# A change to a kernel

A Trainium2 kernel in raw Bass. Each change is traced through the code before it is run; then its result is given, and at the end why.

## The inputs

From the reference program:

~~~python
kernel_name = 'mk_prb_d1_jaxref_r8_3587d5'
~~~

The reference program's inputs, by name, type and shape:

~~~text
L0_attn_x: float32 [8, 1024, 128]
L0_attn_Wq: float32 [6, 128, 128]
L0_attn_bq: float32 [6, 128]
L0_attn_Wk: float32 [6, 128, 128]
L0_attn_bk: float32 [6, 128]
L0_attn_Wv: float32 [6, 128, 128]
L0_attn_bv: float32 [6, 128]
L0_attn_Wo: float32 [6, 128, 128]
L0_attn_bo: float32 [6, 128]
L0_attn_omega: float32 [6, 8, 8]
L0_attn_g1: float32 [6, 128]
L0_attn_be1: float32 [6, 128]
L0_attn_W1: float32 [6, 128, 512]
L0_attn_bf1: float32 [6, 512]
L0_attn_W2: float32 [6, 512, 128]
L0_attn_bf2: float32 [6, 128]
L0_attn_g2: float32 [6, 128]
L0_attn_be2: float32 [6, 128]
L0_ffn_weight_q: int8 [128, 128]
L0_ffn_weight_scale: float32 [128]
L0_ffn_bias: float32 [128]
~~~

## The kernel

This version passes the check below. Parts that the changes do not touch are left out, as marked.

~~~python
import concourse.bass as bass
from concourse import mybir
from contextlib import ExitStack
F32 = mybir.dt.float32
BF16 = mybir.dt.bfloat16
I8 = mybir.dt.int8
I32 = mybir.dt.int32
ALU = mybir.AluOpType
ACT = mybir.ActivationFunctionType
AX_X = mybir.AxisListType.X
P = 128
L = 6
H = 16
D = 8
M = 8
FE = 2 * M
NG = 2
CH = 4
T = CH * P
HC = P // 2
NH = 2 * CH
NB = 16
U = L * NB
D1 = D + 1
FF = 512
FB = FF // P
LN_EPS = 1e-5
ATT_EPS = 1e-6
Q_EPS = 1e-6
HEAD_SCALE = D ** -0.25
SQ_SCALE = (0.5 * D ** -0.5) ** 0.5
ROUND = 12582912.0
# ... lines 33 to 42 left out
V_BQ, V_BK, V_G1, V_BE1, V_G2, V_BE2, V_BF1 = 0, 1, 2, 3, 4, 5, 6
V_OM = V_BF1 + FB
NV = V_OM + M
R_BV, R_G1, R_BE1, R_BF2, R_G2, R_BE2, R_BON = range(7)
NR = 7
W_Q, W_K, W_V, W_O, W_1, W_2 = 0, P, 2 * P, 3 * P, 4 * P, 4 * P + FF
# ... lines 49 to 55 stand in the diff
    with ExitStack() as ctx:
        def sb(name, shape, dt=F32):
            return ctx.enter_context(nc.sbuf_tensor(name, shape, dt))
        def sem(name):
            return ctx.enter_context(nc.semaphore(name))
        cst = sb("cst", [P, C_ALL])
# ... lines 62 to 67 stand in the diff
        wi8 = sb("wi8", [P, P // 4], I32)
        wi = sb("wi", [P, P], BF16)
        x_tok = sb("x_tok", [P, NB, T])
        x_dim = sb("x_dim", [P, NB, T])
        xin = sb("xin", [P, 2, T])
        z0 = sb("z0", [P, T])
        qk = sb("qk", [P, 2, T])
        sq = sb("sq", [P, 2, T])
# ... lines 76 to 78 left out
        vbd = sb("vbd", [P, 2, CH, H, 2 * D1])
        pw = sb("pw", [P, 2, 4, T])
        cum = sb("cum", [P, 2, NH, 4 * D1])
        st = sb("st", [P, NH, NG, 8 * D1])
        rden = sb("rden", [P, 2, 2, 2 * H])
        a_tok = sb("a_tok", [P, 2, 2, P])
# ... lines 85 to 94 stand in the diff
        hs = sb("hs", [P, T])
        xs = sb("xs", [P, T])
# ... lines 97 to 113 stand in the diff
            attended den_ready rden_ready att_ready att_transposed adim_stored
# ... lines 115 to 122 stand in the diff
                self.eng = eng
            def wait(self, name, u, per, k):
                if u >= 0:
                    self.eng.wait_ge(s[name], per * u + k)
            def wait_state(self, u, k):
                if u >= 0:
                    self.eng.wait_ge(s["state_added"], (2 * NH - 1) * (u // 2) + NH * (u % 2) + k)
        def state_adds(u):
            return NH - u % 2
        class Step:
# ... lines 133 to 158 stand in the diff
            sp.dma_start(cst[:, :], const).then_inc(s["const_loaded"], 16)
# ... lines 160 to 165 stand in the diff
            load_x(0)
            load_x(1)
            def load_layer(l):
# ... lines 169 to 171 left out
                sp.dma_start(w[:, i, W_V:W_V + P], Wv[l, :, :]).then_inc(s["weights_loaded"], 16)
                sp.dma_start(r[:, i, :, :].rearrange("p a b -> p (a b)"), rows[l, :, :].to_broadcast([P, NR * P]))\
                    .then_inc(s["weights_loaded"], 16)
                sp.dma_start(w[:, i, W_O:W_O + P], Wo[l, :, :]).then_inc(s["weights_loaded"], 16)
# ... lines 176 to 215 stand in the diff
                    name, per, k = freed[before[0]]
                    ck.wait(name, before[1], per, k)
                return bank_of[what, u]
# ... lines 219 to 229 left out
            def logits(f, half):
# ... lines 231 to 252 left out
            def values_in(f):
                to = bank("v", f)
                for n in range(CH):
                    last = mm(to[:, n * P:(n + 1) * P], x_dim[:, f % NB, n * P:(n + 1) * P], weights(f, W_V),
                              start=True, stop=True)
                last.then_inc(s["v_projected"], 1)
            def transpose_keys(f, g):
                ck.wait("features_ready", f, 4, 2 * g + 2)
                to = bank(("kt0", "kt1")[g], f)
                for n in range(CH):
                    last = pe.transpose(to[:, n * P:(n + 1) * P], feat[:, f % 2, 1, g, n * P:(n + 1) * P], ident)
                last.then_inc(s["k_transposed"], 1)
# ... lines 265 to 319 left out
            def transpose_att(a):
                ck.wait("att_ready", a, 2, 2)
                to = bank("att", a)[:, :].rearrange("p (m n c i) -> p m n c i", m=2, n=2, c=2)
                for m in range(2):
                    for cp in range(2):
                        last = pe.transpose(to[:, m, :, cp, :], a_tok[:, m, cp, :], ident)
                last.then_inc(s["att_transposed"], 1)
            def project_out(b):
                ck.wait("adim_stored", b, 1, 1)
                to = bank("wo", b)
                for n in range(CH):
                    last = mm(to[:, n * P:(n + 1) * P], a_dim[:, n * P:(n + 1) * P], weights(b, W_O), start=True, stop=True)
                last.then_inc(s["o_projected"], 1)
            def transpose_z(what, u, z, ready, done):
                ck.wait(ready, u, 1, 1)
                to = bank(what, u)
                for n in range(CH):
                    last = pe.transpose(to[:, n * P:(n + 1) * P], z[:, n * P:(n + 1) * P], ident)
                last.then_inc(s[done], 1)
            def hidden(b, k):
                if k == 0:
                    ck.wait("h1_dim_ready", b, 1, 1)
                mm(bank(("h0", "h1", "h2", "h3")[k], b)[:, :], weights(b, W_1 + k * P), h1_dim[:, :], start=True, stop=True)\
                    .then_inc(s["hidden_ready"], 1)
            def feed_down(c, half):
# ... lines 345 to 347 left out
                to = bank_of["ff", c]
                for n in (2 * half, 2 * half + 1):
                    for k in range(FB):
                        last = mm(to[:, n * P:(n + 1) * P], relu[:, k, n * P:(n + 1) * P], weights(c, W_2 + k * P),
# ... lines 352 to 358 stand in the diff
                    project_out(g.b)
                if g.f is not None:
# ... lines 361 to 363 left out
                    scores(g.a, 1)
                    keys_values(g.a)
# ... lines 366 to 415 stand in the diff
                ck.wait("projected", f, 2, j + 1)
                ck.wait("logits_ready", f - 1, 4, 4)
                act.activation(qk[:, j, :], bank_of["qk"[j], f][:, :], ACT.Identity, bias=vec[:, l, V_BQ + j:V_BQ + j + 1])\
# ... lines 419 to 429 left out
            def mask_queries(f, g):
                ck.wait("features_ready", f, 4, 2 * g + 2)
                ck.wait("scores_ready", f - 1, 8, 8)
                for e in range(2):
                    act.activation(qm[:, g, e, :], feat[:, f % 2, 0, g, :], ACT.Copy, scale=cst[:, C_EVEN + e:C_EVEN + e + 1])\
                        .then_inc(s["q_masked"], 1)
            def store_keys(f, g):
# ... lines 437 to 463 stand in the diff
                    act.activation(x_dim[:, g.c % NB, :], bank_of["z2", g.c][:, :], ACT.Identity, bias=vec[:, l, V_BE2:V_BE2 + 1],
                                   scale=vec[:, l, V_G2:V_G2 + 1]).then_inc(s["xdim_stored"], 1)
                if g.pre is not None:
                    ck.wait("z0_transposed", g.pre, 1, 1)
                    act.activation(x_dim[:, g.pre, :], bank_of["x0", g.pre][:, :], ACT.Copy).then_inc(s["x0_dim"], 1)
                if g.a is not None:
# ... lines 470 to 489 stand in the diff
                                vec[:, l, V_OM:V_OM + M].unsqueeze(1).to_broadcast([P, 8, M]), ALU.mult).then_inc(s["om_ready"], 1)
            v.tensor_copy(wi[:, :], wi8[:, :].bitcast(I8)).then_inc(s["wi_ready"], 1)
            dve.wait_ge(s["vbd_set"], 1)
# ... lines 493 to 495 left out
            def norm_stats(src, i, wait_stats, s_stats, s_mv):
                for n in range(CH):
                    v.bn_stats(stats[:, i, n, :], src[:, n * P:(n + 1) * P]).then_inc(s[s_stats], 1)
                wait_stats()
                v.memset(spare[:, :], 0.0)
                for n in range(CH):
                    v.bn_aggr(mv[:, i, n, :], stats[:, i, n, :]).then_inc(s[s_mv], 1)
            def normalise(dst, src, i, signal):
                for n in range(CH):
                    last = v.tensor_scalar(dst[:, n * P:(n + 1) * P], src[:, n * P:(n + 1) * P], mv[:, i, n, 0:1],
                                           rstd[:, i, n:n + 1], ALU.subtract, ALU.mult)
                last.then_inc(s[signal], 1)
# ... lines 508 to 534 left out
            def divide(a, m):
                ck.wait("attended", a, 2, m + 1)
                acc = B[:, 0:2 * H * D1].rearrange("p (h k) -> p h k", k=D1)
                v.tensor_scalar(rden[:, m, 0, :], acc[:, :, D], ATT_EPS, None, ALU.add).then_inc(s["den_ready"], 1)
                ck.wait("den_ready", a, 2, m + 1)
                v.reciprocal(rden[:, m, 1, :], rden[:, m, 0, :]).then_inc(s["rden_ready"], 1)
                ck.wait("rden_ready", a, 2, m + 1)
# ... lines 542 to 659 stand in the diff
                return t.rearrange("p (n d) -> p n d", n=CH)
            def inv_std(i, signal_add, signal, wait_added):
                g_.tensor_tensor(vep[:, i, :], mv[:, i, :, 1], eps4, ALU.add).then_inc(s[signal_add], 1)
                wait_added()
                g_.tensor_tensor(rstd[:, i, :], vep[:, i, :], pow4, ALU.pow).then_inc(s[signal], 1)
            def normalise(dst, src, i, signal):
                for n in range(CH):
# ... lines 667 to 672 stand in the diff
                    pool.wait_ge(s["weights_loaded"], 16 * LOADS * (l + 1))
                    g_.tensor_tensor(r[:, l % 2, R_BE1, :], r[:, l % 2, R_BE1, :], r[:, l % 2, R_BF2, :], ALU.add)\
                        .then_inc(s["rows_summed"], 1)
# ... lines 676 to 697 stand in the diff
                    g_.tensor_tensor(by_chunk(hs[:, :]), by_chunk(z1[:, :]), r[:, l % 2, R_G1, :].unsqueeze(1).to_broadcast(chunks),
                                     ALU.mult).then_inc(s["h1_scaled"], 1)
                    ck.wait("h1_scaled", g.b, 1, 1)
# ... lines 701 to 745 stand in the diff
    c[:, C_ID:C_ID + P] = np.eye(P)
    c[:, C_CAUSAL:C_CAUSAL + HC] = (p[:, None] % HC <= p[None, :HC]) / FE
    head = np.arange(8 * D1) // D1
    c[:, C_STATE:C_STATE + 8 * D1] = (p[:, None] // FE == head[None, :]) / FE
# ... lines 750 to 759 left out
def kernel(**inputs):
# ... lines 761 to 763 left out
    given = {n[8:]: np.asarray(a) for n, a in inputs.items() if n.startswith("L0_attn_")}
    arrays = {f"in_{n}": np.ascontiguousarray(given[n]) for n in ["x", "Wq", "Wk", "Wv", "Wo", "W1", "W2"]}
# ... lines 766 to 769 left out
    arrays["in_vectors"] = np.ascontiguousarray(np.concatenate(
        [given["bq"][:, q_cols, None], given["bk"][:, k_cols, None]] + [given[n][:, :, None] for n in ["g1", "be1", "g2", "be2"]]
        + [given["bf1"].reshape(L, FB, P).transpose(0, 2, 1), np.tile(given["omega"], (1, H, 1))], axis=2))
    bo_next = np.concatenate([given["bo"][1:], np.zeros_like(given["bo"][:1])])
# ... lines 774 to 779 stand in the diff
    arrays["const_table"] = constants(np)
    nc = bacc.Bacc("TRN2", target_bir_lowering=False, num_devices=1)
    args = [nc.dram_tensor(n, a.shape, mybir.dt.from_np(a.dtype), kind="ExternalInput").ap() for n, a in arrays.items()]
    out = nc.dram_tensor("result", arrays["in_x"].shape, F32, kind="ExternalOutput").ap()
# ... lines 784 to 786 left out
~~~

## The check

Each version is built for the chip and then run in the instruction-level simulator with its race detector on. The run must end, and the outputs must be finite and agree with the reference within bounds. A version can fail by a data race, a semaphore race, a deadlock, NaN or inf, wrong values, a read of memory that it has not written, or a refusal by the build. The simulator fills memory that was never written with NaN and refuses most reads of bytes that still belong to an earlier tile.

## Change 1, to the kernel above

~~~diff
--- before.py
+++ after.py
@@ -49,7 +49,7 @@
 W_ALL = 4 * P + 2 * FF
 LOADS = 7
 Q_HEADS = (0, 8, 4, 12)
-def build(nc, x, Wq, Wk, Wv, Wo, W1, W2, vectors, rows, bo_first, wq_t, wscale, bias, const, out):
+def build(nc, x, Wq, Wk, Wv, Wo, W1, W2, vectors, rows, bo_first, be2_last, wq_t, wscale, bias, const, out):
     x_v = x.rearrange("b (k n p) d -> (b k) p n d", n=CH, p=P)
     out_v = out.rearrange("b (k n p) d -> (b k) p n d", n=CH, p=P)
     W2_v = W2.rearrange("l (f p) n -> l p f n", p=P)
@@ -62,6 +62,7 @@
         w = sb("w", [P, 2, W_ALL])
         r = sb("r", [P, 2, NR, P])
         bo0 = sb("bo0", [P, P])
+        q_rows = sb("q_rows", [P, 3, P])
         vec = sb("vec", [P, L, NV])
         b_sq = sb("b_sq", [P, L, 2])
         om = sb("om", [P, L, 64])
@@ -85,10 +86,10 @@
         a_dim = sb("a_dim", [P, T])
         t1 = sb("t1", [P, T])
         t2 = sb("t2", [P, T])
-        stats = sb("stats", [P, 3, CH, 6])
-        mv = sb("mv", [P, 3, CH, 2])
-        vep = sb("vep", [P, 3, CH])
-        rstd = sb("rstd", [P, 3, CH])
+        stats = sb("stats", [P, 4, CH, 6])
+        mv = sb("mv", [P, 4, CH, 2])
+        vep = sb("vep", [P, 4, CH])
+        rstd = sb("rstd", [P, 4, CH])
         spare = sb("spare", [P, 1])
         z1 = sb("z1", [P, T])
         z2 = sb("z2", [P, T])
@@ -97,17 +98,19 @@
         h1 = sb("h1", [P, 2, T])
         h1_dim = sb("h1_dim", [P, T])
         relu = sb("relu", [P, FB, T])
-        q_rows = r[:, 0, 0:2, :]
-        z, tb = z1, t2
-        qT = sq[:, 0, 0:T // 2].bitcast(BF16)
-        biased = h1_dim
-        amax = sb("amax", [P, 2, 3, CH])
-        x_last = pw[:, 0, :, :]
+        xe = sb("xe", [P, T])
+        ze = sb("ze", [P, T])
+        qe = sb("qe", [P, 2, T])
+        amax = sb("amax", [P, 3, CH])
+        qT = sb("qT", [P, T], BF16)
+        acc = qe[:, 1, :]
+        res = sb("res", [P, 2, T])
+        back = xin
         X = ctx.enter_context(nc.psum_tensor("X", [P, 4, 512], F32))
         B = ctx.enter_context(nc.psum_tensor("B", [P, 512], F32))
         G = [ctx.enter_context(nc.psum_tensor(f"G{i}", [P, 512], F32)) for i in range(3)]
         ident = cst[:, C_ID:C_ID + P]
-        names = """const_loaded rows_loaded weights_loaded rows_summed om_ready bsq_ready vbd_set cum_set
+        names = """const_loaded q_rows_summed weights_loaded rows_summed om_ready bsq_ready vbd_set cum_set
             x_loaded0 x_loaded1 stats0 mv0 vep0 rstd0 z0_ready z0_transposed x0_dim x0_tok
             projected operands_ready logits_half logits_ready features_ready q_masked v_projected v_stored
             k_transposed ktok_stored scores_ready pw_ready kv_ready state_added state_ready
@@ -115,8 +118,8 @@
             o_projected t1_ready stats1 mv1 vep1 rstd1 z1_ready z1_transposed h1_scaled h1_ready h1_dim_ready
             hidden_ready relu_ready ff_down t2_ready stats2 mv2 vep2 rstd2 z2_ready z2_transposed
             x_scaled x_stored xdim_stored
-            f_loaded0 f_loaded1 f_loaded2 f_loaded3 f_stats f_mv f_vep f_rstd f_z f_amax f_scale f_inv f_mul f_low f_q f_transposed
-            f_qT f_acc f_mm f_xsum f_bias f_out stored0 stored1 wi_ready""".split()
+            xe_loaded e_stats e_mv e_vep e_rstd ze_ready amax_ready e_scale e_inverse e_scaled e_rounded e_ready
+            e_transposed qT_ready e_product e_rescaled x_shifted e_summed e_stored back_loaded out_stored wi_ready""".split()
         s = {n: sem(n) for n in names}
         class Clock:
             def __init__(self, eng):
@@ -133,26 +136,29 @@
             def __init__(self, i):
                 def unit(lag, end=U):
                     return i + lag if 0 <= i + lag < end else None
+                self.i = i
                 self.pre, self.f, self.a, self.b, self.c = unit(2, NB), unit(1), unit(0), unit(-1), unit(-2)
+                self.more = self.c is not None and self.c < U - NB
+            def quant(self, k):
+                e, off = divmod(self.i - 2 - k, 5)
+                return e if off == 0 and 0 <= e < NB else None
         steps = [Step(i) for i in range(-2, U + 2)]
         freed = {"wo": ("t1_ready", 1, 1), "q": ("operands_ready", 4, 2), "k": ("operands_ready", 4, 4),
                  "ff": ("t2_ready", 1, 1), "v": ("v_stored", 2, 2), "kt0": ("ktok_stored", 2, 1),
                  "kt1": ("ktok_stored", 2, 2), "z1": ("h1_dim_ready", 1, 1), "h0": ("relu_ready", 4, 1),
                  "h1": ("relu_ready", 4, 2), "h2": ("relu_ready", 4, 3), "h3": ("relu_ready", 4, 4),
-                 "z2": ("xdim_stored", 1, 1), "x0": ("x0_dim", 1, 1), "att": ("adim_stored", 1, 1)}
+                 "z2": ("xdim_stored", 1, 1), "x0": ("x0_dim", 1, 1), "att": ("adim_stored", 1, 1),
+                 "eT": ("qT_ready", 1, 1), "e": ("e_rescaled", 1, 1)}
         bank_of, tenant_before = {}, {}
         ring = []
         for g in steps:
-            for what, u in (("wo", g.b), ("q", g.f), ("k", g.f), ("ff", g.c), ("v", g.f), ("kt0", g.f), ("kt1", g.f),
-                            ("z1", g.b), ("h0", g.b), ("h1", g.b), ("h2", g.b), ("h3", g.b), ("z2", g.c),
-                            ("x0", g.pre), ("att", g.a)):
+            for what, u in (("wo", g.b), ("q", g.f), ("k", g.f), ("ff", g.c), ("v", g.f), ("eT", g.quant(4)), ("z1", g.b),
+                            ("kt0", g.f), ("kt1", g.f), ("h0", g.b), ("h1", g.b), ("h2", g.b), ("h3", g.b),
+                            ("e", g.quant(4)), ("z2", g.c if g.more else None), ("x0", g.pre), ("att", g.a)):
                 if u is not None:
                     bank_of[what, u] = G[len(ring) % 3]
                     tenant_before[what, u] = ring[-3] if len(ring) > 2 else None
                     ring.append((what, u))
-        def wait_before(eng, name, value):
-            if not (isinstance(value, int) and value == 0):
-                eng.wait_ge(s[name], value)
         block = ctx.enter_context(nc.Block())
         @block.sync
         def _(sp):
@@ -160,6 +166,10 @@
             sp.dma_start(vec[:, :, :], vectors.rearrange("l p v -> p l v")).then_inc(s["const_loaded"], 16)
             sp.dma_start(wi8[:, :], wq_t).then_inc(s["const_loaded"], 16)
             sp.dma_start(bo0[:, :], bo_first.to_broadcast([P, P])).then_inc(s["const_loaded"], 16)
+            sp.dma_start(q_rows[:, 0, :], wscale.unsqueeze(0).to_broadcast([P, P])).then_inc(s["const_loaded"], 16)
+            sp.dma_start(q_rows[:, 1, :], bias.unsqueeze(0).to_broadcast([P, P])).then_inc(s["const_loaded"], 16)
+            sp.dma_start(q_rows[:, 2, :], be2_last.to_broadcast([P, P])).then_inc(s["const_loaded"], 16)
+            ck = Clock(sp)
             def load_x(b):
                 sp.dma_start(xin[:, b % 2, :].rearrange("p (n d) -> p n d", n=CH), x_v[b, :, :, :])\
                     .then_inc(s[f"x_loaded{b % 2}"], 16)
@@ -176,40 +186,48 @@
                 sp.dma_start(w[:, i, W_1:W_1 + FF], W1[l, :, :]).then_inc(s["weights_loaded"], 16)
                 sp.dma_start(w[:, i, W_2:W_2 + FF].rearrange("p (f n) -> p f n", f=FB), W2_v[l, :, :, :])\
                     .then_inc(s["weights_loaded"], 16)
+            def blocks(t):
+                return t.rearrange("p (n d) -> p n d", n=CH)
             load_layer(0)
-            for b in range(2, NB):
-                sp.wait_ge(s["z0_ready"], b - 1)
-                load_x(b)
-            load_layer(1)
-            for l in range(2, L):
-                sp.wait_ge(s["ff_down"], (l - 1) * NB)
-                sp.wait_ge(s["x_stored"], (l - 1) * NB)
-                sp.wait_ge(s["weights_loaded"], 16 * LOADS * l)
-                load_layer(l)
-            sp.wait_ge(s["xdim_stored"], U)
-            sp.wait_ge(s["x_stored"], U)
-            sp.dma_start(q_rows[:, 0, :], wscale.unsqueeze(0).to_broadcast([P, P])).then_inc(s["rows_loaded"], 16)
-            sp.dma_start(q_rows[:, 1, :], bias.unsqueeze(0).to_broadcast([P, P])).then_inc(s["rows_loaded"], 16)
-            def f_load(b, p):
-                sp.dma_start(x_last[:, p, :].rearrange("p (n d) -> p n d", n=CH), x_v[b, :, :, :]).then_inc(s[f"f_loaded{p}"], 16)
-            def f_store(b, p):
-                sp.wait_ge(s["f_out"], b + 1)
-                sp.dma_start(out_v[b, :, :, :], relu[:, 2 * p, :].rearrange("p (n d) -> p n d", n=CH)).then_inc(s[f"stored{p}"], 16)
-            for b in range(4):
-                f_load(b, b)
-            with sp.Fori(0, NB // 4 - 1) as i:
-                for p in range(4):
-                    f_store(i * 4 + p, p % 2)
-                    f_load(i * 4 + 4 + p, p)
-            for b in range(NB - 4, NB):
-                f_store(b, b % 2)
-            for p in range(2):
-                sp.wait_ge(s[f"stored{p}"], 16 * (NB // 2))
+            for g in steps:
+                if g.pre is not None and g.pre + 1 < NB and g.pre >= 1:
+                    ck.wait("z0_ready", g.pre - 1, 1, 1)
+                    load_x(g.pre + 1)
+                if g.i == 0:
+                    load_layer(1)
+                if g.c is not None and g.c % NB == 0 and NB <= g.c < U - NB:
+                    l = g.c // NB
+                    ck.wait("ff_down", g.c - 1, 1, 1)
+                    ck.wait("x_stored", g.c - 1, 1, 1)
+                    sp.wait_ge(s["weights_loaded"], 16 * LOADS * (l + 1))
+                    load_layer(l + 1)
+                e = g.quant(0)
+                if e is not None:
+                    ck.wait("ze_ready", e - 1, 1, 1)
+                    ck.wait("x_shifted", e - 1, 1, 1)
+                    sp.dma_start(blocks(xe[:, :]), x_v[e, :, :, :]).then_inc(s["xe_loaded"], 16)
+                e = g.quant(5)
+                if e is not None:
+                    ck.wait("e_summed", e, 1, 1)
+                    sp.dma_start(out_v[e, :, :, :], blocks(res[:, e % 2, :])).then_inc(s["e_stored"], 16)
+                if g.b is not None and g.b >= U - NB:
+                    b = g.b - (U - NB)
+                    ck.wait("e_stored", b, 16, 16)
+                    if b >= 2:
+                        ck.wait("x_stored", g.b - 2, 1, 1)
+                    sp.dma_start(blocks(back[:, b % 2, :]), out_v[b, :, :, :]).then_inc(s["back_loaded"], 16)
+                if g.c is not None and g.c >= U - NB:
+                    b = g.c - (U - NB)
+                    ck.wait("x_stored", g.c, 1, 1)
+                    ck.wait("back_loaded", b, 16, 16)
+                    sp.dma_start(out_v[b, :, :, :], blocks(x_tok[:, b, :])).then_inc(s["out_stored"], 16)
+            sp.wait_ge(s["e_stored"], 16 * NB)
+            sp.wait_ge(s["out_stored"], 16 * NB)
         @block.tensor
         def _(pe):
             ck = Clock(pe)
             mm = pe.matmul
-            pe.wait_ge(s["const_loaded"], 64)
+            pe.wait_ge(s["const_loaded"], 112)
             def bank(what, u):
                 before = tenant_before[what, u]
                 if before is not None:
@@ -352,7 +370,22 @@
                                   start=(k == 0), stop=(k == FB - 1))
                 if half == 1:
                     last.then_inc(s["ff_down"], 1)
+            def transpose_quantised(e):
+                ck.wait("e_ready", e, 1, 1)
+                to = bank("eT", e)
+                for n in range(CH):
+                    last = pe.transpose(to[:, n * P:(n + 1) * P], qe[:, 0, n * P:(n + 1) * P], ident)
+                last.then_inc(s["e_transposed"], 1)
+            def multiply_quantised(e):
+                ck.wait("qT_ready", e, 1, 1)
+                if e == 0:
+                    pe.wait_ge(s["wi_ready"], 1)
+                to = bank("e", e)
+                for n in range(CH):
+                    last = mm(to[:, n * P:(n + 1) * P], qT[:, n * P:(n + 1) * P], wi[:, :], start=True, stop=True)
+                last.then_inc(s["e_product"], 1)
             for g in steps:
+                e = g.quant(4)
                 if g.a is not None:
                     scores(g.a, 0)
                 if g.b is not None:
@@ -366,50 +399,40 @@
                 if g.c is not None:
                     feed_down(g.c, 0)
                 if g.f is not None:
+                    values_in(g.f)
                     logits(g.f, 0)
+                    logits(g.f, 1)
                 if g.c is not None:
                     feed_down(g.c, 1)
+                if e is not None:
+                    transpose_quantised(e)
+                if g.a is not None:
+                    attend(g.a, 0)
+                if g.b is not None:
+                    transpose_z("z1", g.b, z1, "z1_ready", "z1_transposed")
                 if g.f is not None:
-                    logits(g.f, 1)
-                if g.a is not None:
-                    attend(g.a, 0)
-                if g.f is not None:
-                    values_in(g.f)
                     transpose_keys(g.f, 0)
+                    transpose_keys(g.f, 1)
+                if g.b is not None:
+                    hidden(g.b, 0)
+                    hidden(g.b, 1)
                 if g.a is not None:
                     attend(g.a, 1)
-                if g.f is not None:
-                    transpose_keys(g.f, 1)
-                if g.b is not None:
-                    transpose_z("z1", g.b, z1, "z1_ready", "z1_transposed")
-                    for k in range(FB):
-                        hidden(g.b, k)
-                if g.c is not None:
+                if g.b is not None:
+                    hidden(g.b, 2)
+                    hidden(g.b, 3)
+                if e is not None:
+                    multiply_quantised(e)
+                if g.more:
                     transpose_z("z2", g.c, z2, "z2_ready", "z2_transposed")
                 if g.pre is not None:
                     transpose_z("x0", g.pre, z0, "z0_ready", "z0_transposed")
                 if g.a is not None:
                     transpose_att(g.a)
-            pe.wait_ge(s["xdim_stored"], U)
-            pe.wait_ge(s["wi_ready"], 1)
-            def last_pass(i):
-                pe.wait_ge(s["f_q"], i + 1)
-                wait_before(pe, "f_qT", i)
-                for n in range(CH):
-                    last = pe.transpose(G[0][:, n * P:(n + 1) * P], h1[:, 0, n * P:(n + 1) * P], ident)
-                last.then_inc(s["f_transposed"], 1)
-                pe.wait_ge(s["f_qT"], i + 1)
-                wait_before(pe, "f_acc", i * CH)
-                for n in range(CH):
-                    last = mm(G[1][:, n * P:(n + 1) * P], qT[:, n * P:(n + 1) * P], wi[:, :], start=True, stop=True)
-                last.then_inc(s["f_mm"], 1)
-            last_pass(0)
-            with pe.Fori(1, NB) as i:
-                last_pass(i)
         @block.scalar
         def _(act):
             ck = Clock(act)
-            act.wait_ge(s["const_loaded"], 64)
+            act.wait_ge(s["const_loaded"], 112)
             act.wait_ge(s["bsq_ready"], 1)
             def operands(f, j):
                 l = f // NB
@@ -437,27 +460,42 @@
                 ck.wait("k_transposed", f, 2, g + 1)
                 ck.wait("kv_ready", f - 1, 1, 1)
                 act.activation(ktok[:, g, :], bank_of[("kt0", "kt1")[g], f][:, :], ACT.Copy).then_inc(s["ktok_stored"], 1)
+            def hide(b, k):
+                ck.wait("hidden_ready", b, 4, k + 1)
+                act.activation(relu[:, k, :], bank_of[("h0", "h1", "h2", "h3")[k], b][:, :], ACT.Relu,
+                               bias=vec[:, b // NB, V_BF1 + k:V_BF1 + k + 1]).then_inc(s["relu_ready"], 1)
             for g in steps:
+                e = g.quant(4)
                 if g.f is not None:
                     operands(g.f, 0)
                     operands(g.f, 1)
                     for i in range(4):
                         features(g.f, i)
-                    for i in range(NG):
-                        mask_queries(g.f, i)
-                        store_keys(g.f, i)
+                if e is not None:
+                    ck.wait("e_transposed", e, 1, 1)
+                    ck.wait("e_product", e - 1, 1, 1)
+                    act.activation(qT[:, :], bank_of["eT", e][:, :], ACT.Copy).then_inc(s["qT_ready"], 1)
+                if g.f is not None:
+                    mask_queries(g.f, 0)
                 if g.b is not None:
                     l = g.b // NB
                     ck.wait("z1_transposed", g.b, 1, 1)
                     ck.wait("hidden_ready", g.b - 1, 4, 4)
                     act.activation(h1_dim[:, :], bank_of["z1", g.b][:, :], ACT.Identity, bias=vec[:, l, V_BE1:V_BE1 + 1],
                                    scale=vec[:, l, V_G1:V_G1 + 1]).then_inc(s["h1_dim_ready"], 1)
+                if g.f is not None:
+                    store_keys(g.f, 0)
+                    store_keys(g.f, 1)
+                if g.b is not None:
                     ck.wait("ff_down", g.b - 1, 1, 1)
-                    for k in range(FB):
-                        ck.wait("hidden_ready", g.b, 4, k + 1)
-                        act.activation(relu[:, k, :], bank_of[("h0", "h1", "h2", "h3")[k], g.b][:, :], ACT.Relu,
-                                       bias=vec[:, l, V_BF1 + k:V_BF1 + k + 1]).then_inc(s["relu_ready"], 1)
-                if g.c is not None:
+                    hide(g.b, 0)
+                    hide(g.b, 1)
+                if g.f is not None:
+                    mask_queries(g.f, 1)
+                if g.b is not None:
+                    hide(g.b, 2)
+                    hide(g.b, 3)
+                if g.more:
                     l = g.c // NB
                     ck.wait("z2_transposed", g.c, 1, 1)
                     ck.wait("v_projected", g.c, 1, 1)
@@ -470,20 +508,13 @@
                     ck.wait("att_transposed", g.a, 1, 1)
                     ck.wait("o_projected", g.a - 1, 1, 1)
                     act.activation(a_dim[:, :], bank_of["att", g.a][:, :], ACT.Copy).then_inc(s["adim_stored"], 1)
-            def last_pass(i):
-                act.wait_ge(s["f_transposed"], i + 1)
-                wait_before(act, "f_mm", i)
-                act.activation(qT, G[0][:, :], ACT.Copy).then_inc(s["f_qT"], 1)
-            last_pass(0)
-            with act.Fori(1, NB) as i:
-                last_pass(i)
         @block.vector
         def _(dve):
             v = nc.vector
             ck = Clock(dve)
             v.memset(vbd[:, :, :, :, :].rearrange("p a n h k -> p (a n h k)"), 0.0).then_inc(s["vbd_set"], 1)
             v.memset(cum[:, 0, 0, :], 0.0).then_inc(s["cum_set"], 1)
-            dve.wait_ge(s["const_loaded"], 64)
+            dve.wait_ge(s["const_loaded"], 112)
             v.tensor_scalar(b_sq[:, :, :], vec[:, :, V_BQ:V_BQ + 2], SQ_SCALE, None, ALU.mult).then_inc(s["bsq_ready"], 1)
             for l in range(L):
                 v.tensor_tensor(om[:, l, :].rearrange("p (a m) -> p a m", m=M), cst[:, C_OM:C_OM + 64].rearrange("p (a m) -> p a m", m=M),
@@ -542,118 +573,111 @@
                 ck.wait("att_transposed", a - 1, 1, 1)
                 v.tensor_tensor(a_tok[:, m, :, :].rearrange("p c (h k) -> p (c h) k", k=D), acc[:, :, 0:D],
                                 rden[:, m, 1, :].unsqueeze(2).to_broadcast([P, 2 * H, D]), ALU.mult).then_inc(s["att_ready"], 1)
+            def add_rest(b):
+                ck.wait("o_projected", b, 1, 1)
+                ck.wait("z1_ready", b - 1, 1, 1)
+                if b < NB:
+                    ck.wait("x0_tok", b, 1, 1)
+                else:
+                    ck.wait("x_stored", b - NB, 1, 1)
+                v.tensor_tensor(t1[:, :], bank_of["wo", b][:, :], x_tok[:, b % NB, :], ALU.add).then_inc(s["t1_ready"], 1)
+            def add_hidden(c):
+                ck.wait("ff_down", c, 1, 1)
+                ck.wait("h1_ready", c, 1, 1)
+                ck.wait("z2_ready", c - 1, 1, 1)
+                v.tensor_tensor(t2[:, :], bank_of["ff", c][:, :], h1[:, c % 2, :], ALU.add).then_inc(s["t2_ready"], 1)
+            def store_values(f):
+                ck.wait("v_projected", f, 1, 1)
+                ck.wait("attended", f - 2, 2, 2)
+                if f % NB == 0:
+                    dve.wait_ge(s["weights_loaded"], 16 * LOADS * (f // NB + 1))
+                    dve.wait_ge(s["vbd_set"], 3)
+                for c in range(2):
+                    part = slice(HC * c, HC * (c + 1))
+                    v.tensor_tensor(vbd[part, f % 2, :, :, c * D1:c * D1 + D],
+                                    bank_of["v", f][part, :].rearrange("p (n h k) -> p n h k", n=CH, h=H),
+                                    r[part, f // NB % 2, R_BV, :].rearrange("p (h k) -> p h k", h=H).unsqueeze(1)
+                                    .to_broadcast([HC, CH, H, D]), ALU.add).then_inc(s["v_stored"], 1)
+            def quantise_scale(e):
+                ck.wait("ze_ready", e, 1, 1)
+                v.tensor_reduce(amax[:, 0, :], ze[:, :].rearrange("p (n d) -> p n d", n=CH), AX_X, ALU.max,
+                                apply_absolute_value=True).then_inc(s["amax_ready"], 1)
+                ck.wait("amax_ready", e, 1, 1)
+                v.tensor_scalar(amax[:, 1, :], amax[:, 0, :], Q_EPS, 1.0 / 127.0, ALU.max, ALU.mult).then_inc(s["e_scale"], 1)
+                ck.wait("e_scale", e, 1, 1)
+                v.reciprocal(amax[:, 2, :], amax[:, 1, :]).then_inc(s["e_inverse"], 1)
+                ck.wait("e_inverse", e, 1, 1)
+                for n in range(CH):
+                    last = v.tensor_scalar(qe[:, 0, n * P:(n + 1) * P], ze[:, n * P:(n + 1) * P], amax[:, 2, n:n + 1], ROUND,
+                                           ALU.mult, ALU.add)
+                last.then_inc(s["e_scaled"], 1)
+            def quantise_round(e):
+                ck.wait("e_scaled", e, 1, 1)
+                ck.wait("e_summed", e - 1, 1, 1)
+                v.tensor_scalar(qe[:, 1, :], qe[:, 0, :], -ROUND, 127.0, ALU.add, ALU.min).then_inc(s["e_rounded"], 1)
+                ck.wait("e_rounded", e, 1, 1)
+                v.tensor_scalar(qe[:, 0, :], qe[:, 1, :], -128.0, None, ALU.max).then_inc(s["e_ready"], 1)
+            def rescale(e):
+                ck.wait("e_product", e, 1, 1)
+                ck.wait("e_summed", e - 1, 1, 1)
+                for n in range(CH):
+                    last = v.scalar_tensor_tensor(acc[:, n * P:(n + 1) * P], bank_of["e", e][:, n * P:(n + 1) * P],
+                                                  amax[:, 1, n:n + 1], q_rows[:, 0, :], ALU.mult, ALU.mult)
+                last.then_inc(s["e_rescaled"], 1)
             for g in steps:
                 if g.a is not None:
                     mask_scores(g.a, 0)
                 if g.b is not None:
-                    ck.wait("o_projected", g.b, 1, 1)
-                    ck.wait("z1_ready", g.b - 1, 1, 1)
-                    if g.b < NB:
-                        ck.wait("x0_tok", g.b, 1, 1)
-                    else:
-                        ck.wait("x_stored", g.b - NB, 1, 1)
-                    v.tensor_tensor(t1[:, :], bank_of["wo", g.b][:, :], x_tok[:, g.b % NB, :], ALU.add).then_inc(s["t1_ready"], 1)
+                    add_rest(g.b)
+                    ck.wait("t1_ready", g.b, 1, 1)
+                    norm_stats(t1, 1, lambda: ck.wait("stats1", g.b, 4, 4), "stats1", "mv1")
                 if g.a is not None:
                     mask_scores(g.a, 1)
                     add_states(g.a)
                 if g.b is not None:
-                    ck.wait("t1_ready", g.b, 1, 1)
-                    norm_stats(t1, 1, lambda: ck.wait("stats1", g.b, 4, 4), "stats1", "mv1")
+                    ck.wait("rstd1", g.b, 1, 1)
+                    ck.wait("z1_transposed", g.b - 1, 1, 1)
+                    ck.wait("h1_scaled", g.b - 1, 1, 1)
+                    normalise(z1, t1, 1, "z1_ready")
                 if g.pre is not None:
                     dve.wait_ge(s[f"x_loaded{g.pre % 2}"], 16 * (g.pre // 2 + 1))
                     ck.wait("z0_ready", g.pre - 1, 1, 1)
                     norm_stats(xin[:, g.pre % 2, :], 0, lambda: ck.wait("stats0", g.pre, 4, 4), "stats0", "mv0")
                 if g.c is not None:
-                    ck.wait("ff_down", g.c, 1, 1)
-                    ck.wait("h1_ready", g.c, 1, 1)
-                    ck.wait("z2_ready", g.c - 1, 1, 1)
-                    v.tensor_tensor(t2[:, :], bank_of["ff", g.c][:, :], h1[:, g.c % 2, :], ALU.add).then_inc(s["t2_ready"], 1)
+                    add_hidden(g.c)
+                if g.f is not None:
+                    store_values(g.f)
                 if g.a is not None:
                     divide(g.a, 0)
-                if g.b is not None:
-                    ck.wait("rstd1", g.b, 1, 1)
-                    ck.wait("z1_transposed", g.b - 1, 1, 1)
-                    ck.wait("h1_scaled", g.b - 1, 1, 1)
-                    normalise(z1, t1, 1, "z1_ready")
-                if g.f is not None:
-                    ck.wait("v_projected", g.f, 1, 1)
-                    ck.wait("attended", g.f - 2, 2, 2)
-                    if g.f % NB == 0:
-                        dve.wait_ge(s["weights_loaded"], 16 * LOADS * (g.f // NB + 1))
-                        dve.wait_ge(s["vbd_set"], 3)
-                    for c in range(2):
-                        part = slice(HC * c, HC * (c + 1))
-                        v.tensor_tensor(vbd[part, g.f % 2, :, :, c * D1:c * D1 + D],
-                                        bank_of["v", g.f][part, :].rearrange("p (n h k) -> p n h k", n=CH, h=H),
-                                        r[part, g.f // NB % 2, R_BV, :].rearrange("p (h k) -> p h k", h=H).unsqueeze(1)
-                                        .to_broadcast([HC, CH, H, D]), ALU.add).then_inc(s["v_stored"], 1)
                 if g.c is not None:
                     ck.wait("t2_ready", g.c, 1, 1)
                     norm_stats(t2, 2, lambda: ck.wait("stats2", g.c, 4, 4), "stats2", "mv2")
-                if g.a is not None:
-                    divide(g.a, 1)
-                if g.c is not None:
                     ck.wait("rstd2", g.c, 1, 1)
-                    ck.wait("z2_transposed", g.c - 1, 1, 1)
+                    if g.c <= U - NB:
+                        ck.wait("z2_transposed", g.c - 1, 1, 1)
                     ck.wait("x_scaled", g.c - 1, 1, 1)
                     normalise(z2, t2, 2, "z2_ready")
-            dve.wait_ge(s["xdim_stored"], U)
-            dve.wait_ge(s["x_stored"], U)
-            dve.wait_ge(s["rows_loaded"], 32)
-            def block_stats(i, p):
-                i, p = i + p // 4, p % 4
-                wait_before(dve, "f_mv", i * 16 + 4 * p)
-                dve.wait_ge(s[f"f_loaded{p}"], i * 16 + 16)
-                norm_stats(x_last[:, p, :], p % 2, lambda: dve.wait_ge(s["f_stats"], i * 16 + 4 * p + 4), "f_stats", "f_mv")
-            def quantise(i, p):
-                k, h = i * 4 + p, p % 2
-                dve.wait_ge(s["f_rstd"], k + 1)
-                for n in range(CH):
-                    last = v.tensor_scalar(z[:, n * P:(n + 1) * P], x_last[:, p, n * P:(n + 1) * P],
-                                           mv[:, h, n, 0:1], rstd[:, h, n:n + 1], ALU.subtract, ALU.mult)
-                last.then_inc(s["f_z"], 1)
-                dve.wait_ge(s["f_z"], k + 1)
-                v.tensor_reduce(amax[:, h, 0, :], z[:, :].rearrange("p (n d) -> p n d", n=CH), AX_X, ALU.max,
-                                apply_absolute_value=True).then_inc(s["f_amax"], 1)
-                dve.wait_ge(s["f_amax"], k + 1)
-                v.tensor_scalar(amax[:, h, 1, :], amax[:, h, 0, :], Q_EPS, 1.0 / 127.0, ALU.max, ALU.mult).then_inc(s["f_scale"], 1)
-                dve.wait_ge(s["f_scale"], k + 1)
-                v.reciprocal(amax[:, h, 2, :], amax[:, h, 1, :]).then_inc(s["f_inv"], 1)
-                dve.wait_ge(s["f_inv"], k + 1)
-                for n in range(CH):
-                    last = v.tensor_scalar(t1[:, n * P:(n + 1) * P], z[:, n * P:(n + 1) * P], amax[:, h, 2, n:n + 1], ROUND,
-                                           ALU.mult, ALU.add)
-                last.then_inc(s["f_mul"], 1)
-                dve.wait_ge(s["f_mul"], k + 1)
-                v.tensor_scalar(tb[:, :], t1[:, :], -ROUND, 127.0, ALU.add, ALU.min).then_inc(s["f_low"], 1)
-                dve.wait_ge(s["f_low"], k + 1)
-                wait_before(dve, "f_transposed", k)
-                v.tensor_scalar(h1[:, 0, :], tb[:, :], -128.0, None, ALU.max).then_inc(s["f_q"], 1)
-            def rescale(i, p):
-                k = i * 4 + p
-                dve.wait_ge(s["f_mm"], k + 1)
-                wait_before(dve, "f_bias", k)
-                for n in range(CH):
-                    v.scalar_tensor_tensor(hs[:, n * P:(n + 1) * P], G[1][:, n * P:(n + 1) * P], amax[:, p % 2, 1, n:n + 1],
-                                           q_rows[:, 0, :], ALU.mult, ALU.mult).then_inc(s["f_acc"], 1)
-            def last_pass(i, first=False, final=False):
-                for p in range(4):
-                    if not (final and p == 3):
-                        block_stats(i, p + 1)
-                    quantise(i, p)
-                    if not (first and p == 0):
-                        rescale(i, p - 1)
-            block_stats(0, 0)
-            last_pass(0, first=True)
-            with dve.Fori(1, NB // 4 - 1) as i:
-                last_pass(i)
-            last_pass(NB // 4 - 1, final=True)
-            rescale(NB // 4 - 1, 3)
+                if g.a is not None:
+                    divide(g.a, 1)
+                e = g.quant(0)
+                if e is not None:
+                    ck.wait("xe_loaded", e, 16, 16)
+                    ck.wait("ze_ready", e - 1, 1, 1)
+                    norm_stats(xe, 3, lambda: ck.wait("e_stats", e, 4, 4), "e_stats", "e_mv")
+                e = g.quant(2)
+                if e is not None:
+                    quantise_scale(e)
+                e = g.quant(3)
+                if e is not None:
+                    quantise_round(e)
+                e = g.quant(4)
+                if e is not None:
+                    rescale(e)
         @block.gpsimd
         def _(pool):
             g_ = nc.gpsimd
             ck = Clock(pool)
-            pool.wait_ge(s["const_loaded"], 64)
+            pool.wait_ge(s["const_loaded"], 112)
             eps4, pow4 = cst[:, C_EPS:C_EPS + CH], cst[:, C_POW:C_POW + CH]
             chunks = [P, CH, P]
             def by_chunk(t):
@@ -667,6 +691,7 @@
                     last = g_.tensor_scalar(dst[:, n * P:(n + 1) * P], src[:, n * P:(n + 1) * P], mv[:, i, n, 0:1],
                                             rstd[:, i, n:n + 1], ALU.subtract, ALU.mult)
                 last.then_inc(s[signal], 1)
+            g_.tensor_tensor(q_rows[:, 1, :], q_rows[:, 1, :], q_rows[:, 2, :], ALU.add).then_inc(s["q_rows_summed"], 1)
             for g in steps:
                 if g.f is not None and g.f % NB == 0:
                     l = g.f // NB
@@ -676,22 +701,9 @@
                     g_.tensor_tensor(r[:, l % 2, R_BE2, :], r[:, l % 2, R_BE2, :], r[:, l % 2, R_BON, :], ALU.add)\
                         .then_inc(s["rows_summed"], 1)
                 if g.b is not None:
+                    l = g.b // NB
                     ck.wait("mv1", g.b, 4, 4)
                     inv_std(1, "vep1", "rstd1", lambda: ck.wait("vep1", g.b, 1, 1))
-                if g.pre is not None:
-                    ck.wait("mv0", g.pre, 4, 4)
-                    inv_std(0, "vep0", "rstd0", lambda: ck.wait("vep0", g.pre, 1, 1))
-                    ck.wait("rstd0", g.pre, 1, 1)
-                    ck.wait("z0_transposed", g.pre - 1, 1, 1)
-                    normalise(z0, xin[:, g.pre % 2, :], 0, "z0_ready")
-                    ck.wait("z0_ready", g.pre, 1, 1)
-                    g_.tensor_tensor(by_chunk(x_tok[:, g.pre, :]), by_chunk(z0[:, :]), bo0[:, :].unsqueeze(1).to_broadcast(chunks),
-                                     ALU.add).then_inc(s["x0_tok"], 1)
-                if g.c is not None:
-                    ck.wait("mv2", g.c, 4, 4)
-                    inv_std(2, "vep2", "rstd2", lambda: ck.wait("vep2", g.c, 1, 1))
-                if g.b is not None:
-                    l = g.b // NB
                     ck.wait("z1_ready", g.b, 1, 1)
                     pool.wait_ge(s["rows_summed"], 2 * l + 2)
                     ck.wait("h1_ready", g.b - 1, 1, 1)
@@ -701,45 +713,51 @@
                     ck.wait("t2_ready", g.b - 2, 1, 1)
                     g_.tensor_tensor(by_chunk(h1[:, g.b % 2, :]), by_chunk(hs[:, :]),
                                      r[:, l % 2, R_BE1, :].unsqueeze(1).to_broadcast(chunks), ALU.add).then_inc(s["h1_ready"], 1)
+                if g.pre is not None:
+                    ck.wait("mv0", g.pre, 4, 4)
+                    inv_std(0, "vep0", "rstd0", lambda: ck.wait("vep0", g.pre, 1, 1))
+                    ck.wait("rstd0", g.pre, 1, 1)
+                    ck.wait("z0_transposed", g.pre - 1, 1, 1)
+                    ck.wait("x0_tok", g.pre - 1, 1, 1)
+                    normalise(z0, xin[:, g.pre % 2, :], 0, "z0_ready")
                 if g.c is not None:
                     l = g.c // NB
+                    ck.wait("mv2", g.c, 4, 4)
+                    inv_std(2, "vep2", "rstd2", lambda: ck.wait("vep2", g.c, 1, 1))
                     ck.wait("z2_ready", g.c, 1, 1)
                     ck.wait("x_stored", g.c - 1, 1, 1)
                     g_.tensor_tensor(by_chunk(xs[:, :]), by_chunk(z2[:, :]), r[:, l % 2, R_G2, :].unsqueeze(1).to_broadcast(chunks),
                                      ALU.mult).then_inc(s["x_scaled"], 1)
                     ck.wait("x_scaled", g.c, 1, 1)
                     ck.wait("t1_ready", g.c, 1, 1)
-                    g_.tensor_tensor(by_chunk(x_tok[:, g.c % NB, :]), by_chunk(xs[:, :]),
-                                     r[:, l % 2, R_BE2, :].unsqueeze(1).to_broadcast(chunks), ALU.add).then_inc(s["x_stored"], 1)
-            pool.wait_ge(s["rows_loaded"], 32)
-            def row_scale(k, p):
-                pool.wait_ge(s["f_mv"], k * 4 + 4)
-                inv_std(p % 2, "f_vep", "f_rstd", lambda: pool.wait_ge(s["f_vep"], k + 1))
-            def result(k, p):
-                g_.tensor_tensor(relu[:, 2 * (p % 2) + 1, :], x_last[:, p, :], x_tok[:, k, :], ALU.add).then_inc(s["f_xsum"], 1)
-                pool.wait_ge(s["f_acc"], k * 4 + 4)
-                wait_before(pool, "f_out", k)
-                g_.tensor_tensor(by_chunk(biased[:, :]), by_chunk(hs[:, :]), q_rows[:, 1, :].unsqueeze(1).to_broadcast(chunks),
-                                 ALU.add).then_inc(s["f_bias"], 1)
-                pool.wait_ge(s["f_bias"], k + 1)
-                pool.wait_ge(s["f_xsum"], k + 1)
-                if not isinstance(k, int):
-                    pool.wait_ge(s[f"stored{p % 2}"], (k - p) * 8 + 16 * (p // 2))
-                elif k >= 2:
-                    pool.wait_ge(s[f"stored{p % 2}"], 16 * (k // 2))
-                g_.tensor_tensor(relu[:, 2 * (p % 2), :], relu[:, 2 * (p % 2) + 1, :], biased[:, :], ALU.add).then_inc(s["f_out"], 1)
-            def last_pass(i, first=False, final=False):
-                for p in range(4):
-                    if not (final and p == 3):
-                        row_scale(i * 4 + p + 1, p + 1)
-                    if not (first and p == 0):
-                        result(i * 4 + p - 1 if p or isinstance(i, int) else (i - 1) * 4 + 3, (p - 1) % 4)
-            row_scale(0, 0)
-            last_pass(0, first=True)
-            with pool.Fori(1, NB // 4 - 1) as i:
-                last_pass(i)
-            last_pass(NB // 4 - 1, final=True)
-            result(NB - 1, 3)
+                    if g.more:
+                        g_.tensor_tensor(by_chunk(x_tok[:, g.c % NB, :]), by_chunk(xs[:, :]),
+                                         r[:, l % 2, R_BE2, :].unsqueeze(1).to_broadcast(chunks), ALU.add).then_inc(s["x_stored"], 1)
+                    else:
+                        ck.wait("back_loaded", g.c - (U - NB), 16, 16)
+                        g_.tensor_tensor(x_tok[:, g.c % NB, :], xs[:, :], back[:, g.c % 2, :], ALU.add).then_inc(s["x_stored"], 1)
+                if g.pre is not None:
+                    ck.wait("z0_ready", g.pre, 1, 1)
+                    g_.tensor_tensor(by_chunk(x_tok[:, g.pre, :]), by_chunk(z0[:, :]), bo0[:, :].unsqueeze(1).to_broadcast(chunks),
+                                     ALU.add).then_inc(s["x0_tok"], 1)
+                e = g.quant(1)
+                if e is not None:
+                    ck.wait("e_mv", e, 4, 4)
+                    inv_std(3, "e_vep", "e_rstd", lambda: ck.wait("e_vep", e, 1, 1))
+                    ck.wait("e_rstd", e, 1, 1)
+                    ck.wait("e_scaled", e - 1, 1, 1)
+                    normalise(ze, xe, 3, "ze_ready")
+                    if e == 0:
+                        pool.wait_ge(s["q_rows_summed"], 1)
+                    if e >= 2:
+                        ck.wait("e_stored", e - 2, 16, 16)
+                    g_.tensor_tensor(by_chunk(res[:, e % 2, :]), by_chunk(xe[:, :]), q_rows[:, 1, :].unsqueeze(1).to_broadcast(chunks),
+                                     ALU.add).then_inc(s["x_shifted"], 1)
+                e = g.quant(5)
+                if e is not None:
+                    ck.wait("e_rescaled", e, 1, 1)
+                    ck.wait("x_shifted", e, 1, 1)
+                    g_.tensor_tensor(res[:, e % 2, :], res[:, e % 2, :], acc[:, :], ALU.add).then_inc(s["e_summed"], 1)
 def constants(np):
     c = np.zeros((P, C_ALL), np.float32)
     p = np.arange(P)
@@ -774,6 +792,7 @@
     arrays["in_rows"] = np.ascontiguousarray(np.concatenate(
         [given[n] for n in ["bv", "g1", "be1", "bf2", "g2", "be2"]] + [bo_next], axis=1)[:, None, :])
     arrays["in_bo_first"] = np.ascontiguousarray(given["bo"][0:1])
+    arrays["in_be2_last"] = np.ascontiguousarray(given["be2"][L - 1:L])
     arrays["in_weight_q"] = np.ascontiguousarray(np.asarray(inputs["L0_ffn_weight_q"]).T).view(np.int32)
     arrays["in_weight_scale"] = np.ascontiguousarray(inputs["L0_ffn_weight_scale"])
     arrays["in_bias"] = np.ascontiguousarray(inputs["L0_ffn_bias"])
~~~

### Trace

1. The diff, in order.
 - `build` gains `be2_last`; `q_rows` gets its own storage of 3 rows.
 - `stats`, `mv`, `vep`, `rstd` go from 3 to 4 slots.
 - New `xe`, `ze`, `qe`, `qT`, `res`; `acc` aliases `qe[:, 1]`; `back` aliases `xin`.
 - Semaphores: the `f_*`, `stored0/1` family goes; `xe_loaded`, `e_*`, `back_loaded`, `out_stored` arrive.
 - `Step` gains `more` and `quant(k)`; the G ring gains `eT` and `e` and is reordered.
 - SP becomes one loop over steps, with `res` stored to `out`, read back, and stored again.
 - PE, ACT, DVE and Pool spread the quantised pass over the steps and reorder work.
 - The host adds `in_be2_last`.

2. Constants. SP now issues 4 + 3 loads on `const_loaded`, so 7 * 16 = 112, and every other engine waits for 112. `q_rows[:, 0..2]` are covered. Pool adds row 2 into row 1 and waits `q_rows_summed` at `e == 0` before reading it. This closes.

3. Schedule of `quant`. `quant(k)` gives e at i = 2 + k + 5e. For e = 0: load and statistics at 2, `ze` at 3, scale at 4, round at 5, product at 6, sum and store at 7. For e = 7 these are 37 to 42; for e = 15, 77 to 82. The last step is 97, so all 16 tiles run.

4. Does the ring match PE's order? Ring with e: wo, q, k, ff, v, eT, z1, kt0, kt1, h0..h3, e, z2, x0, att. PE runs `values_in` after `feed_down(g.c, 0)`, then eT, z1, kt0, kt1, h0, h1, h2, h3, e, z2, x0, att. It agrees. v waits for q's `operands_ready`; eT waits for k's; z1 waits for `t2_ready`, given by DVE's `add_hidden` without needing z1's transpose.

5. Can the reorder deadlock? PE's `hidden(b, 1)` takes kt0's bank and needs `ktok_stored`; ACT gives it after `h1_dim_ready`, which needs `z1_transposed`, earlier on PE, and `hidden_ready` of the tile before, from PE's step before. h2 needs kt1's store, also before `hide`. h3 needs `relu_ready` of h0, and ACT's `hide(g.b, 0)` precedes. DVE's `divide(g.a, 1)` needs `attend(g.a, 1)`, which follows h1; nothing between needs `divide(g.a, 1)`. DVE's `normalise(z2)` waits for `rstd2` from Pool, whose waits before it are on `z1_ready`, `t2_ready` and `mv0`, all earlier on DVE. `logits`, `attend` and the `pw` waits are left out. No cycle shows.

6. Buffers of the new pass. Load e waits `ze_ready` and `x_shifted` of e - 1, so both Pool reads of `xe` are over; `ze_ready` implies the statistics too. `qe[:, 0]` for e + 1 is written at step 9 + 5e, after `rescale(e)` has seen `e_product`, hence after the transpose. `qe[:, 1]` as `acc` is written after `e_product`, which follows `e_ready`, the last read of the rounded values. The next rounding waits `e_summed`. `ze` is rewritten after `e_scaled` of e - 1. These close. DVE's scalar pointers are preceded by waits on their producers, as the Trainium skill's VectorE page requires.

7. `z2`. For g.c >= 80 no transpose runs; `g.c <= U - NB` keeps the wait at c = 80 for transpose 79 and drops it later. `x_scaled` still guards Pool's read. Values at the end: x + bias + be2_last + product, read back and added to `xs` = z2 * g2. That is the same sum.

8. `xe_loaded` as a DMA count. Load e is issued only after `ze_ready` of e - 1, which follows DVE's wait for 16 * e. One load is in flight at a time, so no other load can fill the count. `weights_loaded` likewise has `16 * LOADS * (l + 1)` awaited before `load_layer(l + 1)`.

9. `back_loaded`: can another load meet the wait? At i = 81, g.b = 80: SP issues load b = 0 into `back[:, 0]`. At i = 82, g.b = 81: it waits `e_stored` >= 32, skips the `x_stored` wait since b < 2, and issues load b = 1. Only then comes `ck.wait("back_loaded", 0, 16, 16)`, value 16. Nothing before load 1 waited for load 0. Both loads add to the one semaphore. Pool's `ck.wait("back_loaded", 0, 16, 16)` has the same value 16.
 The Trainium skill's DMA page says the 16 engines of a DMA finish independently and that two DMAs in flight sharing a semaphore let a wait pass before the first has landed. Ten increments of load 0 and six of load 1 make 16, and Pool then reads `back[:, 0]` partly loaded.
 Middle trip: load b = 8 at i = 89 waits `x_stored` of 86, which does not imply load 7. At that step the wait for load 7 is 128, which load 8 can help meet. Last: load 15 at i = 96 is issued before the wait for load 14, value 240.

10. `e_stored` by the same test. Pool at i = 3 + 5e waits `e_stored` >= 16 * (e - 1). For e = 2, i = 13, value 16. Store 0 was issued at 7 and store 1 at 12, with only `e_summed` of 1 between; that wait does not name store 0. So store 1 may help meet 16; the indirect waits are not followed here. In time the stores are five steps apart, yet no wait between them names store 0. This is reached earlier than step 9's case. The earlier code split stores over `stored0` and `stored1`, so that each semaphore had one in flight.

11. `out_stored` is awaited only at its total 256, so it closes. The second store of a block is issued after `back_loaded`, subject to the same weak count. Space grows by about 15 KiB per partition; left-out allocations keep a total from being formed.

12. Weighing. Values, ring order and buffer reuse hold in what is printed. Increments of two unordered DMAs can meet waits on `back_loaded` from b = 0, and perhaps on `e_stored` from e = 2. The waits' ambiguity exists on every schedule, while stale data would show only if completions interleave. A detector of semaphore races is expected to report `e_stored` first.

Verdict before the run: it fails with a semaphore race (chance of passing: 14 in 100).

### Result

The version failed with a semaphore race.

~~~text
SemaphoreRace: Pool (I-54437) waits for semaphore $182 back_loaded >= 32, which can be met by SP (I-224) (incremented it to 32) and also by SP (I-230) (incremented it to 48): on hardware the wait may pass after either.
~~~

## Trying a fix

Step 9 found the shared `back_loaded`. Pool's `>= 32` belongs to b = 1: I-224 is load 1, reaching 32, and I-230 is load 2, reaching 48, held only by `x_stored` of 80. Each parity needs its own count; step 10's `e_stored` gets the same.

~~~diff
--- before.py
+++ after.py
@@ -120,5 +120,6 @@
             x_scaled x_stored xdim_stored
             xe_loaded e_stats e_mv e_vep e_rstd ze_ready amax_ready e_scale e_inverse e_scaled e_rounded e_ready
-            e_transposed qT_ready e_product e_rescaled x_shifted e_summed e_stored back_loaded out_stored wi_ready""".split()
+            e_transposed qT_ready e_product e_rescaled x_shifted e_summed e_stored0 e_stored1 back_loaded0 back_loaded1
+            out_stored wi_ready""".split()
         s = {n: sem(n) for n in names}
         class Clock:
@@ -210,17 +211,18 @@
                 if e is not None:
                     ck.wait("e_summed", e, 1, 1)
-                    sp.dma_start(out_v[e, :, :, :], blocks(res[:, e % 2, :])).then_inc(s["e_stored"], 16)
+                    sp.dma_start(out_v[e, :, :, :], blocks(res[:, e % 2, :])).then_inc(s[f"e_stored{e % 2}"], 16)
                 if g.b is not None and g.b >= U - NB:
                     b = g.b - (U - NB)
-                    ck.wait("e_stored", b, 16, 16)
+                    ck.wait(f"e_stored{b % 2}", b // 2, 16, 16)
                     if b >= 2:
                         ck.wait("x_stored", g.b - 2, 1, 1)
-                    sp.dma_start(blocks(back[:, b % 2, :]), out_v[b, :, :, :]).then_inc(s["back_loaded"], 16)
+                    sp.dma_start(blocks(back[:, b % 2, :]), out_v[b, :, :, :]).then_inc(s[f"back_loaded{b % 2}"], 16)
                 if g.c is not None and g.c >= U - NB:
                     b = g.c - (U - NB)
                     ck.wait("x_stored", g.c, 1, 1)
-                    ck.wait("back_loaded", b, 16, 16)
+                    ck.wait(f"back_loaded{b % 2}", b // 2, 16, 16)
                     sp.dma_start(out_v[b, :, :, :], blocks(x_tok[:, b, :])).then_inc(s["out_stored"], 16)
-            sp.wait_ge(s["e_stored"], 16 * NB)
+            for p in range(2):
+                sp.wait_ge(s[f"e_stored{p}"], 16 * (NB // 2))
             sp.wait_ge(s["out_stored"], 16 * NB)
         @block.tensor
@@ -735,5 +737,5 @@
                                          r[:, l % 2, R_BE2, :].unsqueeze(1).to_broadcast(chunks), ALU.add).then_inc(s["x_stored"], 1)
                     else:
-                        ck.wait("back_loaded", g.c - (U - NB), 16, 16)
+                        ck.wait(f"back_loaded{g.c % 2}", (g.c - (U - NB)) // 2, 16, 16)
                         g_.tensor_tensor(x_tok[:, g.c % NB, :], xs[:, :], back[:, g.c % 2, :], ALU.add).then_inc(s["x_stored"], 1)
                 if g.pre is not None:
@@ -751,5 +753,5 @@
                         pool.wait_ge(s["q_rows_summed"], 1)
                     if e >= 2:
-                        ck.wait("e_stored", e - 2, 16, 16)
+                        ck.wait(f"e_stored{e % 2}", e // 2 - 1, 16, 16)
                     g_.tensor_tensor(by_chunk(res[:, e % 2, :]), by_chunk(xe[:, :]), q_rows[:, 1, :].unsqueeze(1).to_broadcast(chunks),
                                      ALU.add).then_inc(s["x_shifted"], 1)
~~~

Load b waits for `x_stored` of b - 2, which Pool gives after its wait on that parity. Store e follows `e_summed` of e, behind Pool's wait for store e - 2, so SP's later waits also count landed stores in order. Each parity ends at 128. Two more semaphores are taken and no SBUF. The remaining risk is a fault that the message hid, in the reordered steps or left-out lines. Chance of passing: 85 in 100.

The patched version passed the check.

The run confirms that the patched version passes; it was not run on a chip. The patch cures the fault: loads and stores two apart are ordered by Pool's waits, while neighbouring ones may still overlap. It gives up two semaphores and nothing of the change. "held only by `x_stored` of 80" is too narrow: load 2 also follows SP's waits for `e_stored` >= 48 and `back_loaded` >= 16, none implying load 1 landed. The `e_stored` hunks were not tested alone.

## Why change 1 failed

An increment that a wait did not count is safe when it is ordered after the wait, or after the increments that the wait counted; the increments of load 2 were ordered after neither. The Trainium skill's DMA page gives the ground: engines finish independently, so one semaphore belongs to each in-flight slot. Before the change the last pass kept to this with `f_loaded0` to `f_loaded3` and `stored0`, `stored1`.

A chip could be harmed too: increments of load 2 can fill the count while part of `back[:, 1]` is stale, so Pool adds wrong rows.

The trace in hindsight. The trace's verdict was right. Step 9 decided it, through the rule that it applies and its middle trip. Its first trip is false: "Nothing before load 1 waited for load 0". At i = 82 SP first waits for `e_summed` of e = 15, which Pool gives after its own `back_loaded` >= 16 wait, so the fault starts at 32. Hence "Ten increments of load 0 and six of load 1 make 16" cannot occur, and step 12's "`back_loaded` from b = 0" should say b = 1.

Step 12's "report `e_stored` first" is also false: the message names `back_loaded`. No wait between the two stores names store 0, but Pool's waits on `e_stored` ran before the reported wait and none was reported, so step 10's doubt was not borne out; the patched version splits that semaphore too. Step 10's "with only `e_summed` of 1 between" is false: between the two stores SP also waits for `z0_ready`, `ze_ready` and `x_shifted`. Step 5 rested partly on left-out lines, and its list of Pool's waits before `rstd2` is not complete: `mv1`, `mv2` and `z0_transposed` of the tile before stand there too. The first two come from earlier DVE work of the same step and the third from PE's step before, so no cycle follows.

To carry over. When several DMAs raise one semaphore, check for each wait whether every DMA that it does not count is issued after that wait, or after the increments that it counts have arrived. Follow indirect waits on the issuing queue, such as `e_summed`, before naming the first bad trip.
